# A change to a kernel

A Trainium2 kernel in raw Bass. Each change is traced through the code before it is run; then its result is given, and at the end why.

## The inputs

From the reference program:

~~~python
kernel_name = 'mk_xattn_ffn_d1_seqx_r4_270d4d'
~~~

The reference program's inputs, by name, type and shape:

~~~text
x: float32 [8, 256, 256]
ctx_1024: float32 [8, 256, 256]
L0_xattn_Wi_w: float32 [8, 768]
L0_xattn_Wi_b: float32 [8]
L0_xattn_Wf_w: float32 [8, 768]
L0_xattn_Wf_b: float32 [8]
L0_xattn_gn_w: float32 [256]
L0_xattn_gn_b: float32 [256]
L0_ffn_ln_gamma: float32 [256]
L0_ffn_ln_beta: float32 [256]
L0_ffn_mu: float32 [256, 16, 16]
L0_ffn_scale: float32 [1]
L0_ffn_w1: float32 [16, 256, 64]
L0_ffn_b1: float32 [16, 64]
L0_ffn_w2: float32 [16, 64, 256]
L0_ffn_b2: float32 [16, 256]
~~~

## The kernel

This version passes the check below. Parts that the changes do not touch are left out, as marked.

~~~python
from contextlib import ExitStack
import numpy as np
import concourse.bass as bass
from concourse import mybir
F32 = mybir.dt.float32
F32R = mybir.dt.float32r
ALU = mybir.AluOpType
ACT = mybir.ActivationFunctionType
AX = mybir.AxisListType
P = 128
TAU = 32.0 ** 0.5
LN_EPS = 1e-5
NORM_FLOOR_SQ = 1e-24
NEG_BIG = -3.0e38
def xattn_ffn(nc, x, ctx_in, Wi_w, Wi_b, Wf_w, Wf_b, gn_w, gn_b,
              ln_gamma, ln_beta, mu, scale, w1, b1, w2, b2, out):
    NB, SEQ, D = x.shape
    H = Wi_w.shape[0]
    HD = D // H
    V1 = HD + 1
    NC = SEQ // P
    NT = NB * NC
    _, E, S = mu.shape
    HID = w1.shape[2]
    ES = E * S
    DC = D // P
    EC = ES // P
    EP = E // 2
    BH = NB * H
    HPC = P // HD
    EPC = P // S
    assert NC == 2 and DC == 2 and EC == 2 and H == 8 and HID == 64 and NB * S == P
    with ExitStack() as stack:
        def sb(name, shape, dt=F32):
            return stack.enter_context(nc.sbuf_tensor(name, shape, dt))
        def sem(name):
            return stack.enter_context(nc.semaphore(name))
        X = sb("X", [P, NT, D])
        CX = [sb("C0", [P, NB, D]), sb("C1", [P, NB, D])]
        D0 = sb("D0", [P, NC * H * P])
        DEC = [D0[:].rearrange("p (c h i) -> p c h i", c=NC, h=H),
               CX[1][:].rearrange("p b d -> p (b d)").rearrange("p (c h i) -> p c h i", c=NC, h=H)]
        SIN = [v.rearrange("p c h i -> p (c h i)").rearrange("p (e b s) -> p e b s", e=E, b=NB) for v in DEC]
        VE = sb("VE", [P, NT, H, V1])
        ECT = VE[:].rearrange("p t h v -> p (t h v)")[:, 0:NB * EC * SEQ].rearrange(
            "p (b k n) -> p b k n", b=NB, k=EC)
        Q = sb("Q", [P, NT, D])
        QKT = sb("QKT", [P, NT, 2 * DC, P])
        flat = QKT[:].rearrange("p t k n -> p (t k n)")
        W = NC * D
        XN = flat[:, 0:6 * W].rearrange("p (u c d) -> p u c d", u=6, c=NC)
        XNT = flat[:, 6 * W:8 * W].rearrange("p (u k n) -> p u k n", u=2, k=DC)
        LSB = flat[:, 8 * W:10 * W].rearrange("p (u c e) -> p u c e", u=2, c=NC)
        ECB = flat[:, 10 * W:12 * W].rearrange("p (u c e) -> p u c e", u=2, c=NC)
        EDT = flat[:, 12 * W:14 * W].rearrange("p (u k n) -> p u k n", u=2, k=EC)
        ED = flat[:, 14 * W:16 * W].rearrange("p (u c e) -> p u c e", u=2, c=NC)
        SOT = flat[:, 0:8 * W].rearrange("p (k b e s) -> p k b e s", k=DC, b=NB, e=E)
# ... lines 58 to 70 stand in the diff
        GNW = sb("GNW", [P, D])
        GNB = sb("GNB", [P, D])
        GAM = sb("GAM", [P, D])
        BET = sb("BET", [P, D])
        SCL = sb("SCL", [P, 1])
        BG = sb("BG", [P, 1])
        WW = sb("WW", [2 * H, 3 * D])
        WTA = sb("WTA", [P, 6, 2 * H])
        WZ = sb("WZ", [P, 4, 2 * BH + BH - H])
        B1L = sb("B1L", [EP, P])
        B1 = sb("B1", [P, EP])
        B2R = sb("B2R", [P, EC, D])
        W1 = sb("W1", [P, DC, E, HID])
        W2 = sb("W2", [P, EP, D])
        MU = sb("MU", [P, DC, ES])
        MUN = sb("MUN", [P, ES])
        ST = sb("ST", [P, NT, 6])
        MV = sb("MV", [P, NT, 2])
# ... lines 89 to 94 left out
        LF = sb("LF", [BH, SEQ])
        LS = sb("LS", [BH, SEQ])
        CS = sb("CS", [BH, SEQ])
        G = sb("G", [BH, SEQ])
        M = sb("M", [BH, SEQ])
        NM = sb("NM", [BH, SEQ])
        CM = sb("CM", [BH, SEQ])
        ROWS = sb("ROWS", [BH, 4, P])
        TT = sb("TT", [P, 4, BH])
        EK = sb("EK", [P, 2, H, HD])
        KVS = sb("KVS", [P, 2, HPC * V1])
        HT1 = sb("HT1", [P, H, V1])
        HB = sb("HB", [P, 2, NC, H, V1])
# ... lines 108 to 116 stand in the diff
        DM = sb("DM", [P, NB, EC])
        DS = sb("DS", [P, NB, EC])
        DR = sb("DR", [P, NB, EC])
        PS = stack.enter_context(nc.psum_tensor("PS", [P, 8, 512], F32))
        x_in = [sem(f"x_in{b}") for b in range(NB)]
        c_in = [sem(f"c_in{b}") for b in range(NB)]
# ... lines 123 to 134 stand in the diff
        musq = sem("musq")
        mu_sum = sem("mu_sum")
        mu_max = sem("mu_max")
        mu_sqrt = sem("mu_sqrt")
        mu_step = sem("mu_step")
# ... lines 140 to 159 left out
        tok_rows = sem("tok_rows")
        split = sem("split")
        rowsT_ps = sem("rowsT_ps")
# ... lines 163 to 169 stand in the diff
        kv_ps = sem("kv_ps")
        kv_sb = sem("kv_sb")
        ho_ps = sem("ho_ps")
        ho_sb = sem("ho_sb")
        hd_ps = sem("hd_ps")
# ... lines 175 to 189 left out
        xg_sb = sem("xg_sb")
        xn_sb = sem("xn_sb")
        ss_sb = sem("ss_sb")
        rn_step = sem("rn_step")
        rn_sb = sem("rn_sb")
        xnT_ps = sem("xnT_ps")
        xnT_sb = sem("xnT_sb")
        l_ps = sem("l_ps")
        l_sb = sem("l_sb")
        rowmax_sb = sem("rowmax_sb")
        ec_sb = sem("ec_sb")
        lT_ps = sem("lT_ps")
        colmax_sb = sem("colmax_sb")
        edt_sb = sem("edt_sb")
        edt_step = sem("edt_step")
        edt_n = sem("edt_n")
        edT_ps = sem("edT_ps")
        ed_sb = sem("ed_sb")
        ecT_ps = sem("ecT_ps")
        ecT_sb = sem("ecT_sb")
        rc_sb = sem("rc_sb")
        slot_ps = sem("slot_ps")
        slot_sb = sem("slot_sb")
# ... lines 213 to 215 left out
        soa_sb = sem("soa_sb")
        sov_sb = sem("sov_sb")
        soT_ps = sem("soT_ps")
# ... lines 219 to 226 stand in the diff
                return v.partition_broadcast(n)
            def tok(a, b):
                return a[b].rearrange("(c p) d -> p c d", p=P)
            def load(b):
                sp.dma_start(X[:, NC * b:NC * b + NC, :], tok(x, b)).then_inc(x_in[b], 16)
                for c in range(NC):
                    sp.dma_start(CX[c][:, b, :], ctx_in[b, c * P:(c + 1) * P, :]).then_inc(c_in[b], 16)
            load(0)
            sp.dma_start(WW[0:H, :], Wi_w).then_inc(w_in, 16)
            sp.dma_start(WW[H:2 * H, :], Wf_w).then_inc(w_in, 16)
            sp.dma_start(B1L[:], b1.rearrange("(p q) h -> p (q h)", q=2)).then_inc(w_in, 16)
            load(1)
# ... lines 239 to 252 stand in the diff
                head_copies(b)
            sp.dma_start(GNW[:], bc(gn_w)).then_inc(vec_in, 16)
            sp.dma_start(GNB[:], bc(gn_b)).then_inc(vec_in, 16)
            sp.dma_start(GAM[:], bc(ln_gamma)).then_inc(vec_in, 16)
            sp.dma_start(BET[:], bc(ln_beta)).then_inc(vec_in, 16)
            sp.dma_start(SCL[:], bc(scale)).then_inc(vec_in, 16)
            sp.wait_ge(rows_one, 2)
            sp.wait_ge(split, 4)
            for b in range(NB):
                if b >= 1:
                    sp.wait_ge(arg_ps, 4 * b)
                for a in range(2):
                    sp.dma_start(MROW[a:a + 1].bitcast(F32), MHL[H * b:H * b + H, a, :].bitcast(F32)).then_inc(rows_in, 16)
# ... lines 266 to 284 left out
        def _(pool):
# ... lines 286 to 291 left out
            def residual(b):
                xb = X[:, NC * b:NC * b + NC, :]
                pool.tensor_tensor(xb, xb, GNB[:].unsqueeze(1).to_broadcast([P, NC, D]), ALU.add).then_inc(xb_sb, 1)
# ... lines 295 to 299 left out
            pool.affine_select(out=ident[:], in_=ident[:], compare_op=ALU.is_equal, fill=0.0, base=0,
                               pattern=[[-1, P]], channel_multiplier=1).then_inc(consts, 1)
            pool.wait_ge(consts, 3)
            pool.memset(VE[:, :, :, HD:V1], 1.0).then_inc(ve_ones, 1)
            for b in range(NB):
# ... lines 305 to 309 left out
                if b == 0:
                    pool.memset(QZ[:, 0], 0.0).then_inc(qz_zero, 1)
                    pool.wait_ge(mu_in, 16)
                    pool.tensor_tensor(MUQ, MU[:], MU[:], ALU.mult).then_inc(musq, 1)
                if b == 1:
                    pool.memset(QZ[:, 1], 0.0).then_inc(qz_zero, 1)
# ... lines 316 to 318 left out
            bm = blockmask[:].rearrange("p (r v) -> p r v", r=HPC)
            pool.affine_select(out=bm, in_=bm, compare_op=ALU.is_ge, fill=0.0, base=0,
                               pattern=[[-HD, HPC], [0, V1]], channel_multiplier=1).then_inc(const_step, 1)
# ... lines 322 to 327 stand in the diff
            pool.wait_ge(vec_in, 16 * NVEC)
            for b in range(NB // 2):
                residual(b)
            def ev(b):
                if b == 0:
                    pool.wait_ge(rowsT_sb, 1)
                if b >= 2:
# ... lines 335 to 375 stand in the diff
                pool.wait_ge(rn_step, 2 * b + 1)
                pool.tensor_tensor(SS[:, b, 2], SS[:, b, 1], neghalf[:, 0:NC], ALU.pow).then_inc(rn_step, 1)
                pool.wait_ge(rn_step, 2 * b + 2)
                pool.tensor_tensor(SS[:, b, 3], SS[:, b, 2], SCL[:].to_broadcast([P, NC]), ALU.mult).then_inc(rn_sb, 1)
# ... lines 380 to 395 stand in the diff
                act.wait_ge(qk_ps, t + 1)
                act.copy(QKT[:, t].rearrange("p k n -> p (k n)"), PS[:, t % 2, :]).then_inc(qk_sb, 1)
            qk_copy(0)
# ... lines 399 to 403 left out
            for t in range(4, NT):
                qk_copy(t)
            act.wait_ge(row_step, 2)
            act.activation(EF[:], NA[:], ACT.Exp).then_inc(sig_e, 1)
# ... lines 408 to 412 left out
            act.activation(ROWS[:, 0:2, :], CM[:].rearrange("r (c i) -> r c i", c=NC), ACT.Exp,
                           scale=-1.0).then_inc(tok_rows, 1)
            def decay(b, lo, hi):
                for k in range(4 * b + lo, 4 * b + hi):
# ... lines 417 to 420 left out
                    if b >= 2:
                        act.wait_ge(hd_ps, 2 * (b - 2) + 2)
                    act.activation(DEC[b % 2][:, c, 4 * half:4 * half + 4, :],
                                   PS[:, 4 + k % 2, :].rearrange("p (h i) -> p h i", h=4),
                                   ACT.Exp).then_inc(dec_sb, 1)
            def h0(b):
                act.wait_ge(hd_ps, 2 * b + 1)
                if b >= 2:
                    act.wait_ge(nrm_sb, b - 1)
                act.copy(HB[:, b % 2, 0], PS[:, 6, 0:H * V1].rearrange("p (h v) -> p h v", h=H)).then_inc(h0_sb, 1)
            def squares(b):
                act.wait_ge(h1_sb, b + 1)
                act.wait_ge(h0_sb, b + 1)
# ... lines 434 to 439 stand in the diff
                    decay(b + 1, 0, 2)
# ... lines 441 to 494 stand in the diff
                    lsb(k - 1)
            for h in range(2):
                act.wait_ge(hpb_sb, h + 1)
                if h == 0:
                    act.wait_ge(hs_zero, 1)
                for q in range(2):
                    rows = slice(q * HID, q * HID + HID)
                    act.activation(HSZ[rows, 4 * h:4 * h + 4, q, :], HPB[rows, 4 * h:4 * h + 4, :],
                                   ACT.Gelu).then_inc(hid_sb, 1)
            for k in range(DC):
                act.wait_ge(so_ps, 2 * k + 2)
                for g in range(2):
                    act.copy(SOT[:, k, :, 4 * g:4 * g + 4, :].rearrange("p b e s -> p e b s"),
                             PS[:, (2 + 4 * k + g) % 8, :].rearrange("p (e b s) -> p e b s", e=4, b=NB)).then_inc(soa_sb, 1)
        @block.tensor
        def _(pe):
            pe.wait_ge(consts, 3)
            def qk_transposes(t):
# ... lines 513 to 519 left out
                for k in range(DC):
                    tr = pe.transpose(PS[:, t % 2, (DC + k) * P:(DC + k + 1) * P], CX[c][:, b, k * P:(k + 1) * P], ident[:])
                tr.then_inc(qk_ps, 1)
            def gates(b):
                pe.wait_ge(qk_sb, NC * (b + 1))
                for k in range(4):
                    mm = pe.matmul(PS[:, 2, 0:SEQ], WZ[:, k, BH - H - H * b:BH - H - H * b + 2 * BH],
# ... lines 527 to 539 left out
            for k in range(DC):
                mm = pe.matmul(PS[:, 3, 0:ES], ones[:], MUQ[:, k], start=(k == 0), stop=(k == DC - 1))
# ... lines 542 to 549 left out
            def args(b, lo, hi):
                if lo == 0:
                    pe.wait_ge(rows_in, 64 * (b + 1))
                for k in range(4 * b + lo, 4 * b + hi):
                    c, half = (k // 2) % 2, k % 2
                    if k >= 2:
# ... lines 556 to 569 stand in the diff
                    if c == 1:
                        pe.wait_ge(row_step, 5)
                if b >= 1:
# ... lines 573 to 579 stand in the diff
                if b == 0:
                    pe.wait_ge(ve_sb, NT)
                    pe.wait_ge(ve_ones, 1)
                if b >= 1:
                    pe.wait_ge(ho_sb, b)
                for hh in range(H // HPC):
                    mm = pe.matmul(PS[:, 7, hh * HPC * V1:(hh + 1) * HPC * V1],
                                   EK[:, b % 2, hh * HPC:(hh + 1) * HPC, :],
                                   VE[:, NC * b, hh * HPC:(hh + 1) * HPC, :].rearrange("p h v -> p (h v)"),
                                   start=True, stop=True)
                mm.then_inc(kv_ps, 1)
            def apply(b):
                pe.wait_ge(kv_sb, b + 1)
                for hh in range(H // HPC):
                    mm = pe.matmul(PS[:, 7, hh * HPC * V1:(hh + 1) * HPC * V1], QKT[:, NC * b + 1, hh, :],
                                   KVS[:, hh, :], start=True, stop=True)
                mm.then_inc(ho_ps, 1)
            def pv(b, c):
                pe.wait_ge(c_sb, NC * b + c + 1)
                if c == 1:
                    pe.wait_ge(h0_sb, b + 1)
                elif b >= 1:
                    pe.wait_ge(h1_sb, b)
                for h in range(H):
# ... lines 604 to 609 stand in the diff
                tr = pe.transpose(PS[:, 5, i * BH:(i + 1) * BH], ROWS[:, i, :], ident[0:BH, 0:BH])
            tr.then_inc(rowsT_ps, 1)
            args(0, 0, 4)
            scores(0, 1)
            state(0)
            for b in range(NB):
                more = b + 1 < NB
                if more:
                    args(b + 1, 0, 2)
# ... lines 619 to 624 stand in the diff
                pv(b, 1)
# ... lines 626 to 695 stand in the diff
                if 2 <= k <= NB + 1:
                    p_lT(k - 2)
                if 4 <= k <= NB + 3:
                    p_slot(k - 4)
            pe.wait_ge(slot_sb, DC * NB)
            pe.wait_ge(moe_in, 16 * (DC + 2 + EC * EPC))
            for e in range(E):
                q, p = e % 2, e // 2
                for k in range(DC):
                    mm = pe.matmul(PS[q * HID:(q + 1) * HID, p // 4, (p % 4) * P:(p % 4 + 1) * P], W1[:, k, e, :],
                                   SIN[k][:, e].rearrange("p b s -> p (b s)"), start=(k == 0), stop=(k == DC - 1))
                if e % 8 == 7:
                    mm.then_inc(hid_ps, 1)
            for k in range(DC):
                for p in range(EP):
                    if k == 0 and p % 4 == 0:
                        pe.wait_ge(hid_sb, 2 * (p // 4) + 2)
                    mm = pe.matmul(PS[:, (2 + 4 * k + p // 2) % 8, (p % 2) * 2 * P:(p % 2 + 1) * 2 * P],
# ... lines 714 to 719 left out
            def soT(b):
                if b >= 2:
                    pe.wait_ge(so_sb, b - 1)
                for k in range(EC):
                    for c in range(DC):
                        tr = pe.transpose(PS[:, 2 + b % 2, k * D + c * P:k * D + (c + 1) * P],
                                          SOT[:, c, b, k * EPC:(k + 1) * EPC, :].rearrange("p e s -> p (e s)"), ident[:])
                tr.then_inc(soT_ps, 1)
            def comb(b):
# ... lines 729 to 731 left out
                for c in range(NC):
                    for k in range(EC):
                        mm = pe.matmul(PS[:, 4 + b % 2, c * D:(c + 1) * D], ECT[:, b, k, c * P:(c + 1) * P],
# ... lines 735 to 742 left out
        def _(dve):
# ... lines 744 to 768 left out
            def norm(b):
                dve.wait_ge(ln_rs, b + 1)
                for t in (NC * b, NC * b + 1):
                    dve.tensor_scalar(Q[:, t], X[:, t], MV[:, t, 0:1], RS[:, t:t + 1],
                                      ALU.subtract, ALU.mult).then_inc(q_sb, 1)
# ... lines 774 to 776 left out
            for b in range(NB):
                norm(b)
# ... lines 779 to 783 left out
                if b == 2:
                    dve.wait_ge(mu_sum, 1)
                    dve.tensor_scalar(MUN[:], PS[:, 3, 0:ES], NORM_FLOOR_SQ, None, ALU.max).then_inc(mu_max, 1)
            dve.wait_ge(mu_sqrt, 1)
            dve.reciprocal(MUN[:], MUN[:]).then_inc(mu_step, 1)
# ... lines 789 to 795 stand in the diff
                                     op1=ALU.min).then_inc(row_step, 1)
            dve.wait_ge(sig_l, 1)
# ... lines 798 to 800 left out
            dve.tensor_tensor_scan(CS[:], ones[0:BH, 0:1].to_broadcast([BH, SEQ]), LS[:], 0.0,
                                   ALU.mult, ALU.add).then_inc(row_step, 1)
            dve.wait_ge(row_step, 4)
            dve.scalar_tensor_tensor(out=G[:], in0=PS[0:BH, 2, 0:SEQ], scalar=BG[0:BH, 0:1], in1=CS[:], op0=ALU.add,
# ... lines 805 to 817 left out
            dve.tensor_copy(TT[:].rearrange("p r n -> p (r n)"), PS[:, 5, 0:4 * BH]).then_inc(rowsT_sb, 1)
            def kv(b):
                dve.wait_ge(kv_ps, b + 1)
                if b == 0:
                    dve.wait_ge(const_step, 4)
                if b >= 1:
                    dve.wait_ge(ho_ps, b)
                dve.tensor_tensor(KVS[:], PS[:, 7, 0:H * V1].rearrange("p (k v) -> p k v", k=2),
                                  blockmask[:].unsqueeze(1).to_broadcast([P, 2, HPC * V1]), ALU.mult).then_inc(kv_sb, 1)
# ... lines 827 to 833 stand in the diff
            def h1(b):
                u = b % 2
                f = TT[:, 3, H * b:H * b + H].unsqueeze(2).to_broadcast([P, H, V1])
                dve.wait_ge(ho_ps, b + 1)
                if b >= 1:
                    dve.wait_ge(h1_sb, b)
                dve.tensor_tensor(HT1[:], PS[:, 7, 0:H * V1].rearrange("p (h v) -> p h v", h=H), f,
                                  ALU.mult).then_inc(ho_sb, 1)
                dve.wait_ge(hd_ps, 2 * b + 2)
                dve.wait_ge(ho_sb, b + 1)
                dve.tensor_tensor(HB[:, u, 1], PS[:, 6, 0:H * V1].rearrange("p (h v) -> p h v", h=H), HT1[:],
                                  ALU.add).then_inc(h1_sb, 1)
            def sm(b, i):
                return SM[:, b % 2, i].rearrange("p (c h) -> p c h", c=NC)
            def post_a(b):
                u, st, n = b % 2, post_step, 8 * b
                rs = HB[:, u, :, :, HD]
                dve.wait_ge(h1_sb, b + 1)
                dve.wait_ge(h0_sb, b + 1)
                dve.scalar_tensor_tensor(out=sm(b, 1), in0=rs, scalar=-1.0, in1=rs, op0=ALU.mult,
                                         op1=ALU.max).then_inc(st, 1)
                dve.wait_ge(st, n + 1)
                dve.scalar_tensor_tensor(out=sm(b, 2), in0=TT[:, 0:2, H * b:H * b + H], scalar=TAU, in1=sm(b, 1),
                                         op0=ALU.mult, op1=ALU.max).then_inc(st, 1)
                dve.wait_ge(st, n + 2)
                dve.tensor_scalar(SM[:, u, 2], SM[:, u, 2], TAU * 1e-6, None, ALU.add).then_inc(st, 1)
                dve.wait_ge(st, n + 3)
                dve.reciprocal(SM[:, u, 3], SM[:, u, 2]).then_inc(st, 1)
                dve.wait_ge(st, n + 4)
                dve.tensor_tensor(SM[:, u, 4], SM[:, u, 3], SM[:, u, 3], ALU.mult).then_inc(st, 1)
                dve.wait_ge(sq_sb, b + 1)
                dve.tensor_reduce(sm(b, 5), SQ[:], AX.X, ALU.add).then_inc(st, 1)
                dve.wait_ge(st, n + 6)
                dve.scalar_tensor_tensor(out=SM[:, u, 6], in0=SM[:, u, 5], scalar=1.0 / HD, in1=SM[:, u, 4],
                                         op0=ALU.mult, op1=ALU.mult).then_inc(st, 1)
            def post_b(b):
                u, st, n = b % 2, post_step, 8 * b
                dve.wait_ge(gn_rs, b + 1)
                dve.tensor_tensor(SM[:, u, 9], SM[:, u, 8], SM[:, u, 3], ALU.mult).then_inc(st, 1)
                dve.wait_ge(st, n + 8)
                fac = sm(b, 9).unsqueeze(3).to_broadcast([P, NC, H, HD]).rearrange("p c h v -> p (c h) v")
                dve.tensor_tensor(NRM[:, u].rearrange("p c (h v) -> p (c h) v", h=H),
                                  HB[:, u, :, :, 0:HD].rearrange("p c h v -> p (c h) v"), fac, ALU.mult).then_inc(nrm_sb, 1)
                dve.wait_ge(nrm_sb, b + 1)
                dve.tensor_tensor(NRM[:, u], NRM[:, u], GNW[:].unsqueeze(1).to_broadcast([P, NC, D]),
                                  ALU.mult).then_inc(gw_sb, 1)
                dve.wait_ge(gw_sb, b + 1)
                dve.wait_ge(xb_sb, b + 1)
                if b == 0:
# ... lines 883 to 899 stand in the diff
                    dve.bn_stats(ST[:, t], Q[:, t]).then_inc(l_st, 1)
                for t in (NC * b, NC * b + 1):
                    dve.wait_ge(l_st, t + 1)
                    dve.bn_aggr(MV[:, t], ST[:, t]).then_inc(l_mv, 1)
                dve.wait_ge(l_mv, NC * (b + 1))
                dve.tensor_scalar(SS[:, b, 4], MV[:, NC * b:NC * b + NC, 1], 1.0 + LN_EPS, LN_EPS * LN_EPS,
# ... lines 906 to 916 stand in the diff
                dve.tensor_reduce(SS[:, b, 7], LSB[:, b % 2], AX.X, ALU.max, negate=True).then_inc(rowmax_sb, 1)
            def colmax(b):
                dve.wait_ge(lT_ps, b + 1)
                dve.tensor_reduce(DM[:, b], PS[:, 2, :].rearrange("p (k n) -> p k n", k=EC), AX.X, ALU.max,
                                  negate=True).then_inc(colmax_sb, 1)
            def dnorm(b):
                dve.wait_ge(edt_sb, EC * (b + 1))
                dve.reciprocal(DR[:, b], DS[:, b]).then_inc(edt_step, 1)
                dve.wait_ge(edt_step, b + 1)
                for k in range(EC):
                    dve.tensor_scalar(EDT[:, b % 2, k], EDT[:, b % 2, k], DR[:, b, k:k + 1], None,
                                      ALU.mult).then_inc(edt_n, 1)
            def ecT(b):
                dve.wait_ge(ecT_ps, b + 1)
                dve.tensor_copy(ECT[:, b].rearrange("p k n -> p (k n)"), PS[:, 4, :]).then_inc(ecT_sb, 1)
            def edc(b):
                dve.wait_ge(edT_ps, b + 1)
# ... lines 934 to 957 stand in the diff
                dve.wait_ge(hid_ps, h + 1)
                dve.tensor_tensor(HPB[:, 4 * h:4 * h + 4, :], PS[:, h, :].rearrange("p (e n) -> p e n", e=4),
                                  B1[:, 4 * h:4 * h + 4].unsqueeze(2).to_broadcast([P, 4, P]), ALU.add).then_inc(hpb_sb, 1)
            for k in range(DC):
# ... lines 962 to 1004 left out
~~~

## The check

Each version is built for the chip and then run in the instruction-level simulator with its race detector on. The run must end, and the outputs must be finite and agree with the reference within bounds. A version can fail by a data race, a semaphore race, a deadlock, NaN or inf, wrong values, a read of memory that it has not written, or a refusal by the build. The simulator fills memory that was never written with NaN and refuses most reads of bytes that still belong to an earlier tile. The race detector takes semaphore waits and drains, with what follows from them, as order. Queue order serves between TensorE's matmuls and transposes, except in the row-tile case below; on another engine it does not order a compute instruction's write after an earlier compute instruction's read, whatever the distance. It also counts as data races, when nothing orders them, two engines on one PSUM bank and 32-partition quadrant, reads included; two matmuls from different row tiles of one tiling mode into one bank and quadrant; and two Pool instructions in which different Q7 cores both read or both write the same 16 partitions, the cores being counted from each operand's start partition. A wait on an engine's compute instruction covers its earlier compute instructions. Most reads of SBUF or PSUM bytes last written under another tensor's name are refused, padding included.

## Change 1, to the kernel above

~~~diff
--- before.py
+++ after.py
@@ -58,13 +58,16 @@
         SO = flat[:, 8 * W:10 * W].rearrange("p (u k d) -> p u k d", u=2, k=EC)
         Y = flat[:, 10 * W:12 * W].rearrange("p (u c d) -> p u c d", u=2, c=NC)
         HPB = flat[:, 12 * W:14 * W].rearrange("p (e n) -> p e n", e=EP)
-        QZ = sb("QZ", [P, 2, NC, DC, HPC, P])
-        HSZ = QZ[:, 0].rearrange("p c k r i -> p (c k r i)").rearrange("p (e q n) -> p e q n", e=EP, q=2)
+        QZ = sb("QZ", [P, 2, HPC, NC, DC, P])
+        HSZ = QZ[:, 0].rearrange("p r c k i -> p (r c k i)").rearrange("p (e q n) -> p e q n", e=EP, q=2)
+        XNQ = QZ[:, 1].rearrange("p r c k i -> p (r c k i)").rearrange("p (u c d) -> p u c d", u=4, c=NC)
         MROW = sb("MROW", [4, H, SEQ], F32R)
         GROW = sb("GROW", [4, H, SEQ], F32R)
         MHL = sb("MHL", [BH, 2, SEQ], F32R)
         GHL = sb("GHL", [BH, 2, SEQ], F32R)
         ident = sb("ident", [P, P])
+        identr = sb("identr", [P, P], F32R)
+        late = sb("late", [P, P], F32R)
         ones = sb("ones", [P, P])
         blockmask = sb("blockmask", [P, HPC * V1])
         neghalf = sb("neghalf", [P, NC * H])
@@ -108,9 +111,8 @@
         SQ = sb("SQ", [P, NC, H, HD])
         SM = sb("SM", [P, 2, 10, NC * H])
         NRM = sb("NRM", [P, 2, NC, D])
-        XH = NRM
         MUQ = NRM[:, 0]
-        JNK = SQ[:, 0].rearrange("p h v -> p (h v)")
+        JNK = sb("JNK", [P, D])
         SS = sb("SS", [P, NB, 8, NC])
         RC = sb("RC", [P, NB, NC])
         RCI = sb("RCI", [P, NB, NC])
@@ -123,12 +125,14 @@
         w_in = sem("w_in")
         mu_in = sem("mu_in")
         vec_in = sem("vec_in")
+        bias_in = sem("bias_in")
         moe_in = sem("moe_in")
         rows_in = sem("rows_in")
         qz_in = [sem("qz_in0"), sem("qz_in1")]
         y_out = [sem("y_out0"), sem("y_out1")]
         consts = sem("consts")
         const_step = sem("const_step")
+        late_step = sem("late_step")
         wT_ps = sem("wT_ps")
         wt_step = sem("wt_step")
         b1_sb = sem("b1_sb")
@@ -163,7 +167,6 @@
         rowsT_sb = sem("rowsT_sb")
         arg_ps = sem("arg_ps")
         dec_sb = sem("dec_sb")
-        dec_mask = sem("dec_mask")
         s_ps = sem("s_ps")
         c_sb = sem("c_sb")
         ek_sb = sem("ek_sb")
@@ -219,8 +222,10 @@
         so_sb = sem("so_sb")
         y_ps = sem("y_ps")
         y_sb = sem("y_sb")
+        def xnb(b):
+            return XN[:, b] if b < 6 else XNQ[:, b - 6]
         block = stack.enter_context(nc.Block())
-        NVEC = 2 * NB + 5
+        NVEC = 5
         @block.sync
         def _(sp):
             def bc(v, n=P):
@@ -239,14 +244,13 @@
             sp.dma_start(MU[:], mu.rearrange("(k p) e s -> p k (e s)", p=P)).then_inc(mu_in, 16)
             for b in range(2, NB):
                 load(b)
+            for g, v in ((0, Wi_b), (1, Wf_b)):
+                for b in range(NB):
+                    sp.dma_start(BG[g * BH + H * b:g * BH + H * b + H, 0:1], v.unsqueeze(1)).then_inc(bias_in, 16)
             def head_copies(b):
                 for i in range(HPC):
                     rows = slice(HD * i, HD * i + HD)
-                    for c in range(NC):
-                        sp.dma_start(QZ[rows, b % 2, c, :, i, :], QKT[rows, NC * b + c, 0:DC, :]).then_inc(qz_in[b % 2], 16)
-            for g, v in ((0, Wi_b), (1, Wf_b)):
-                for b in range(NB):
-                    sp.dma_start(BG[g * BH + H * b:g * BH + H * b + H, 0:1], v.unsqueeze(1)).then_inc(vec_in, 16)
+                    sp.dma_start(QZ[rows, b % 2, i], QKT[rows, NC * b:NC * b + NC, 0:DC, :]).then_inc(qz_in[b % 2], 16)
             sp.wait_ge(qz_zero, 2)
             for b in range(2):
                 sp.wait_ge(qk_sb, NC * (b + 1))
@@ -322,6 +326,13 @@
             pool.wait_ge(const_step, 3)
             pool.affine_select(out=bm, in_=bm, compare_op=ALU.is_gt, fill=0.0, base=HD,
                                pattern=[[HD, HPC], [0, V1]], channel_multiplier=-1).then_inc(const_step, 1)
+            pool.memset(JNK[:, 0:P], 0.0).then_inc(late_step, 1)
+            pool.tensor_copy(identr[:], ident[:]).then_inc(late_step, 1)
+            pool.wait_ge(late_step, 2)
+            pool.affine_select(out=JNK[:, 0:P], in_=JNK[:, 0:P], compare_op=ALU.is_ge, fill=-1e30, base=0,
+                               pattern=[[1, P]], channel_multiplier=-1).then_inc(late_step, 1)
+            pool.wait_ge(late_step, 3)
+            pool.tensor_copy(late[:], JNK[:, 0:P]).then_inc(late_step, 1)
             pool.memset(MROW[:].bitcast(F32), 1.0).then_inc(rows_one, 1)
             pool.memset(GROW[:].bitcast(F32), 1.0).then_inc(rows_one, 1)
             pool.wait_ge(q_sb, NT)
@@ -335,41 +346,18 @@
                     pool.wait_ge(kv_ps, b - 1)
                 e = TT[:, 2, H * b:H * b + H].unsqueeze(2).to_broadcast([P, H, HD])
                 pool.tensor_tensor(EK[:, b % 2], CX[0][:, b].rearrange("p (h v) -> p h v", h=H), e, ALU.mult).then_inc(ek_sb, 1)
-            def masks(b):
-                for c in range(NC):
-                    pool.wait_ge(dec_sb, 4 * b + 2 * c + 2)
-                    d = DEC[b % 2][:, c]
-                    pool.affine_select(out=d, in_=d, compare_op=ALU.is_ge, fill=0.0, base=0,
-                                       pattern=[[0, H], [1, P]], channel_multiplier=-1).then_inc(dec_mask, 1)
             def head_rs(b):
                 u = b % 2
                 pool.wait_ge(post_step, 8 * b + 7)
                 pool.tensor_scalar(SM[:, u, 7], SM[:, u, 6], 1.0, LN_EPS, ALU.mult, ALU.add).then_inc(gn_var, 1)
                 pool.wait_ge(gn_var, b + 1)
                 pool.tensor_tensor(SM[:, u, 8], SM[:, u, 7], neghalf[:], ALU.pow).then_inc(gn_rs, 1)
-            ev(0)
-            for b in range(NB + 1):
-                if b < NB:
-                    masks(b)
-                    if b + 1 < NB:
-                        ev(b + 1)
-                if b >= 1:
-                    head_rs(b - 1)
-                if 1 <= b <= NB // 2:
-                    residual(NB // 2 + b - 1)
             def affine(b):
-                u = b % 2
+                xn = xnb(b)
                 pool.wait_ge(xh_sb, NC * (b + 1))
-                if b >= 6:
-                    pool.wait_ge(slot_ps, b - 5)
-                if b == 0:
-                    pool.wait_ge(hd_ps, 2 * NB)
-                    pool.wait_ge(ho_ps, NB)
-                pool.tensor_tensor(XN[:, b % 6], XH[:, u], GAM[:].unsqueeze(1).to_broadcast([P, NC, D]),
-                                   ALU.mult).then_inc(xg_sb, 1)
+                pool.tensor_tensor(xn, xn, GAM[:].unsqueeze(1).to_broadcast([P, NC, D]), ALU.mult).then_inc(xg_sb, 1)
                 pool.wait_ge(xg_sb, b + 1)
-                pool.tensor_tensor(XN[:, b % 6], XN[:, b % 6], BET[:].unsqueeze(1).to_broadcast([P, NC, D]),
-                                   ALU.add).then_inc(xn_sb, 1)
+                pool.tensor_tensor(xn, xn, BET[:].unsqueeze(1).to_broadcast([P, NC, D]), ALU.add).then_inc(xn_sb, 1)
             def norm(b):
                 pool.wait_ge(ss_sb, NC * (b + 1))
                 pool.tensor_scalar(SS[:, b, 1], SS[:, b, 0], NORM_FLOOR_SQ, 0.0, ALU.max, ALU.add).then_inc(rn_step, 1)
@@ -380,16 +368,24 @@
             def lnrs(b):
                 pool.wait_ge(l_var, b + 1)
                 pool.tensor_tensor(SS[:, b, 6], SS[:, b, 4], neghalf[:, 0:NC], ALU.pow).then_inc(l_rs, 1)
-            lnrs(0)
-            affine(0)
-            lnrs(1)
+            ev(0)
+            ev(1)
+            for b in range(1, NB + 1):
+                head_rs(b - 1)
+                if b + 1 < NB:
+                    ev(b + 1)
+                if 2 <= b < NB:
+                    affine(b - 2)
+                if 3 <= b:
+                    norm(b - 3)
+                if b <= NB // 2:
+                    residual(NB // 2 + b - 1)
+                lnrs(b - 1)
             pool.memset(HSZ, 0.0).then_inc(hs_zero, 1)
-            for k in range(NB):
-                if k + 1 < NB:
-                    affine(k + 1)
-                norm(k)
-                if k + 2 < NB:
-                    lnrs(k + 2)
+            affine(NB - 2)
+            norm(NB - 2)
+            affine(NB - 1)
+            norm(NB - 1)
         @block.scalar
         def _(act):
             def qk_copy(t):
@@ -434,6 +430,49 @@
                 if b >= 1:
                     act.wait_ge(post_step, 8 * (b - 1) + 6)
                 act.activation(SQ[:], HB[:, b % 2, :, :, 0:HD], ACT.Square).then_inc(sq_sb, 1)
+            def sqn(b):
+                act.wait_ge(xn_sb, b + 1)
+                for c in range(NC):
+                    if b or c:
+                        act.wait_ge(ss_sb, NC * b + c)
+                    act.activation(JNK[:], xnb(b)[:, c], ACT.Square, accum_out=SS[:, b, 0, c:c + 1]).then_inc(ss_sb, 1)
+            def xnt(b):
+                act.wait_ge(xnT_ps, b + 1)
+                if b == 0:
+                    act.wait_ge(ho_ps, 4)
+                if b >= 2:
+                    act.wait_ge(l_ps, b - 1)
+                act.copy(XNT[:, b % 2].rearrange("p k n -> p (k n)"), PS[:, 0, :]).then_inc(xnT_sb, 1)
+            def lsb(b):
+                act.wait_ge(l_ps, b + 1)
+                act.wait_ge(rn_sb, b + 1)
+                if b == 0:
+                    act.wait_ge(ho_ps, NB)
+                if b >= 2:
+                    act.wait_ge(lT_ps, b - 1)
+                for c in range(NC):
+                    act.activation(LSB[:, b % 2, c], PS[:, 1, c * ES:(c + 1) * ES], ACT.Copy,
+                                   scale=SS[:, b, 3, c:c + 1]).then_inc(l_sb, 1)
+            def ecb(b):
+                act.wait_ge(rowmax_sb, b + 1)
+                if b >= 2:
+                    act.wait_ge(ecT_ps, b - 1)
+                for c in range(NC):
+                    act.activation(ECB[:, b % 2, c], LSB[:, b % 2, c], ACT.Exp, bias=SS[:, b, 7, c:c + 1],
+                                   accum_out=RC[:, b, c:c + 1]).then_inc(ec_sb, 1)
+            def edt(b):
+                act.wait_ge(colmax_sb, b + 1)
+                if b >= 2:
+                    act.wait_ge(edT_ps, b - 1)
+                for k in range(EC):
+                    act.activation(EDT[:, b % 2, k], PS[:, 2, k * SEQ:(k + 1) * SEQ], ACT.Exp,
+                                   bias=DM[:, b, k:k + 1], accum_out=DS[:, b, k:k + 1]).then_inc(edt_sb, 1)
+            def slot(b):
+                act.wait_ge(slot_ps, b + 1)
+                if b == 0:
+                    act.wait_ge(hd_ps, 2 * NB)
+                for k in range(DC):
+                    act.copy(SIN[k][:, :, b, :], PS[:, 5, k * ES:(k + 1) * ES].rearrange("p (e s) -> p e s", e=E)).then_inc(slot_sb, 1)
             decay(0, 0, 4)
             for b in range(NB):
                 if b + 1 < NB:
@@ -441,54 +480,20 @@
                 h0(b)
                 if b + 1 < NB:
                     decay(b + 1, 2, 4)
+                if b == NB - 1:
+                    xnt(0)
                 squares(b)
-            def sqn(b):
-                act.wait_ge(xn_sb, b + 1)
-                for c in range(NC):
-                    if b or c:
-                        act.wait_ge(ss_sb, NC * b + c)
-                    act.activation(JNK[:], XN[:, b % 6, c], ACT.Square, accum_out=SS[:, b, 0, c:c + 1]).then_inc(ss_sb, 1)
-            def xnt(b):
-                act.wait_ge(xnT_ps, b + 1)
-                if b >= 2:
-                    act.wait_ge(l_ps, b - 1)
-                act.copy(XNT[:, b % 2].rearrange("p k n -> p (k n)"), PS[:, 0, :]).then_inc(xnT_sb, 1)
-            def lsb(b):
-                act.wait_ge(l_ps, b + 1)
-                act.wait_ge(rn_sb, b + 1)
-                if b >= 2:
-                    act.wait_ge(lT_ps, b - 1)
-                for c in range(NC):
-                    act.activation(LSB[:, b % 2, c], PS[:, 1, c * ES:(c + 1) * ES], ACT.Copy,
-                                   scale=SS[:, b, 3, c:c + 1]).then_inc(l_sb, 1)
-            def ecb(b):
-                act.wait_ge(rowmax_sb, b + 1)
-                if b >= 2:
-                    act.wait_ge(ecT_ps, b - 1)
-                for c in range(NC):
-                    act.activation(ECB[:, b % 2, c], LSB[:, b % 2, c], ACT.Exp, bias=SS[:, b, 7, c:c + 1],
-                                   accum_out=RC[:, b, c:c + 1]).then_inc(ec_sb, 1)
-            def edt(b):
-                act.wait_ge(colmax_sb, b + 1)
-                if b >= 2:
-                    act.wait_ge(edT_ps, b - 1)
-                for k in range(EC):
-                    act.activation(EDT[:, b % 2, k], PS[:, 2, k * SEQ:(k + 1) * SEQ], ACT.Exp,
-                                   bias=DM[:, b, k:k + 1], accum_out=DS[:, b, k:k + 1]).then_inc(edt_sb, 1)
-            def slot(b):
-                act.wait_ge(slot_ps, b + 1)
-                if b == 0:
-                    act.wait_ge(hd_ps, 2 * NB)
-                for k in range(DC):
-                    act.copy(SIN[k][:, :, b, :], PS[:, 5, k * ES:(k + 1) * ES].rearrange("p (e s) -> p e s", e=E)).then_inc(slot_sb, 1)
+                if 3 <= b:
+                    sqn(b - 3)
             for k in range(NB + 5):
                 if 3 <= k <= NB + 2:
                     edt(k - 3)
                 if 2 <= k <= NB + 1:
                     ecb(k - 2)
-                if k < NB:
+                if 1 <= k < NB:
                     xnt(k)
-                    sqn(k)
+                if k <= 2:
+                    sqn(k + NB - 3)
                 if 5 <= k:
                     slot(k - 5)
                 if 1 <= k <= NB:
@@ -556,14 +561,18 @@
                         pe.wait_ge(dec_sb, k - 1)
                     elif k == 1:
                         pe.wait_ge(rowsT_sb, 1)
+                    if k == 0:
+                        pe.wait_ge(late_step, 4)
+                    pe.matmul(PS[:, 4 + k % 2, :].rearrange("p (j i) -> p j i", j=4), identr[:],
+                              late[:].unsqueeze(1).to_broadcast([P, 4, P]), start=True, stop=False)
                     for j in range(4):
                         h = 4 * half + j
                         mm = pe.matmul(PS[:, 4 + k % 2, j * P:(j + 1) * P], GROW[0:4, h, c * P:(c + 1) * P],
-                                       MROW[0:4, h, c * P:(c + 1) * P], start=True, stop=True)
+                                       MROW[0:4, h, c * P:(c + 1) * P], start=False, stop=(j == 3))
                     mm.then_inc(arg_ps, 1)
             def scores(b, c):
                 if c == 0:
-                    pe.wait_ge(qz_in[b % 2], 16 * HPC * NC * (b // 2 + 1))
+                    pe.wait_ge(qz_in[b % 2], 16 * HPC * (b // 2 + 1))
                 if b == 0:
                     pe.wait_ge(qk_sb, NT)
                     pe.wait_ge(mu_max, 1)
@@ -573,7 +582,7 @@
                     pe.wait_ge(c_sb, NC * (b - 1) + c + 1)
                 for hh in range(DC):
                     mm = pe.matmul(PS[:, 2 * c + hh, :], QKT[:, NC * b + c, DC + hh, :],
-                                   QZ[:, b % 2, c, hh].rearrange("p r i -> p (r i)"), start=True, stop=True)
+                                   QZ[:, b % 2, :, c, hh, :], start=True, stop=True)
                 mm.then_inc(s_ps, 1)
             def state(b):
                 pe.wait_ge(ek_sb, b + 1)
@@ -604,6 +613,67 @@
                     mm = pe.matmul(PS[:, 6, h * V1:(h + 1) * V1], DEC[b % 2][:, c, h, :], VE[:, NC * b + c, h, :],
                                    start=True, stop=True)
                 mm.then_inc(hd_ps, 1)
+            def p_xnT(b):
+                pe.wait_ge(xn_sb, b + 1)
+                if b >= 1:
+                    pe.wait_ge(xnT_sb, b)
+                if b == 0:
+                    pe.wait_ge(c_sb, NT - 1)
+                    pe.wait_ge(mu_step, 2)
+                for k in range(DC):
+                    for c in range(NC):
+                        tr = pe.transpose(PS[:, 0, k * SEQ + c * P:k * SEQ + (c + 1) * P],
+                                          xnb(b)[:, c, k * P:(k + 1) * P], ident[:])
+                tr.then_inc(xnT_ps, 1)
+            def p_l(b):
+                pe.wait_ge(xnT_sb, b + 1)
+                if b >= 1:
+                    pe.wait_ge(l_sb, NC * b)
+                for c in range(NC):
+                    for k in range(DC):
+                        mm = pe.matmul(PS[:, 1, c * ES:(c + 1) * ES], XNT[:, b % 2, k, c * P:(c + 1) * P], MU[:, k],
+                                       start=(k == 0), stop=(k == DC - 1))
+                mm.then_inc(l_ps, 1)
+            def p_lT(b):
+                pe.wait_ge(l_sb, NC * (b + 1))
+                if b == 0:
+                    pe.wait_ge(c_sb, NT)
+                if b >= 1:
+                    pe.wait_ge(edt_sb, EC * b)
+                for k in range(EC):
+                    for c in range(NC):
+                        tr = pe.transpose(PS[:, 2, k * SEQ + c * P:k * SEQ + (c + 1) * P],
+                                          LSB[:, b % 2, c, k * P:(k + 1) * P], ident[:])
+                tr.then_inc(lT_ps, 1)
+            def p_ecT(b):
+                pe.wait_ge(ec_sb, NC * (b + 1))
+                if b == 0:
+                    pe.wait_ge(dec_sb, 4 * NB)
+                if b >= 1:
+                    pe.wait_ge(ecT_sb, b)
+                for k in range(EC):
+                    for c in range(NC):
+                        tr = pe.transpose(PS[:, 4, k * SEQ + c * P:k * SEQ + (c + 1) * P],
+                                          ECB[:, b % 2, c, k * P:(k + 1) * P], ident[:])
+                tr.then_inc(ecT_ps, 1)
+            def p_edT(b):
+                pe.wait_ge(edt_n, EC * (b + 1))
+                if b >= 1:
+                    pe.wait_ge(ed_sb, b)
+                for c in range(NC):
+                    for k in range(EC):
+                        tr = pe.transpose(PS[:, 3, c * ES + k * P:c * ES + (k + 1) * P],
+                                          EDT[:, b % 2, k, c * P:(c + 1) * P], ident[:])
+                tr.then_inc(edT_ps, 1)
+            def p_slot(b):
+                pe.wait_ge(ed_sb, b + 1)
+                if b >= 1:
+                    pe.wait_ge(slot_sb, DC * b)
+                for k in range(DC):
+                    for c in range(NC):
+                        mm = pe.matmul(PS[:, 5, k * ES:(k + 1) * ES], xnb(b)[:, c, k * P:(k + 1) * P], ED[:, b % 2, c],
+                                       start=(c == 0), stop=(c == NC - 1))
+                mm.then_inc(slot_ps, 1)
             scores(0, 0)
             pe.wait_ge(tok_rows, 3)
             for i in range(4):
@@ -619,6 +689,8 @@
                 pv(b, 0)
                 if more:
                     scores(b + 1, 0)
+                else:
+                    p_xnT(0)
                 apply(b)
                 if more:
                     args(b + 1, 2, 4)
@@ -626,70 +698,12 @@
                 if more:
                     scores(b + 1, 1)
                     state(b + 1)
-            def p_xnT(b):
-                pe.wait_ge(xn_sb, b + 1)
-                if b >= 1:
-                    pe.wait_ge(xnT_sb, b)
-                if b == 0:
-                    pe.wait_ge(c_sb, NT)
-                    pe.wait_ge(dec_sb, 4 * NB)
-                    pe.wait_ge(mu_step, 2)
-                for k in range(DC):
-                    for c in range(NC):
-                        tr = pe.transpose(PS[:, 0, k * SEQ + c * P:k * SEQ + (c + 1) * P],
-                                          XN[:, b % 6, c, k * P:(k + 1) * P], ident[:])
-                tr.then_inc(xnT_ps, 1)
-            def p_l(b):
-                pe.wait_ge(xnT_sb, b + 1)
-                if b >= 1:
-                    pe.wait_ge(l_sb, NC * b)
-                for c in range(NC):
-                    for k in range(DC):
-                        mm = pe.matmul(PS[:, 1, c * ES:(c + 1) * ES], XNT[:, b % 2, k, c * P:(c + 1) * P], MU[:, k],
-                                       start=(k == 0), stop=(k == DC - 1))
-                mm.then_inc(l_ps, 1)
-            def p_lT(b):
-                pe.wait_ge(l_sb, NC * (b + 1))
-                if b >= 1:
-                    pe.wait_ge(edt_sb, EC * b)
-                for k in range(EC):
-                    for c in range(NC):
-                        tr = pe.transpose(PS[:, 2, k * SEQ + c * P:k * SEQ + (c + 1) * P],
-                                          LSB[:, b % 2, c, k * P:(k + 1) * P], ident[:])
-                tr.then_inc(lT_ps, 1)
-            def p_ecT(b):
-                pe.wait_ge(ec_sb, NC * (b + 1))
-                if b >= 1:
-                    pe.wait_ge(ecT_sb, b)
-                for k in range(EC):
-                    for c in range(NC):
-                        tr = pe.transpose(PS[:, 4, k * SEQ + c * P:k * SEQ + (c + 1) * P],
-                                          ECB[:, b % 2, c, k * P:(k + 1) * P], ident[:])
-                tr.then_inc(ecT_ps, 1)
-            def p_edT(b):
-                pe.wait_ge(edt_n, EC * (b + 1))
-                if b >= 1:
-                    pe.wait_ge(ed_sb, b)
-                for c in range(NC):
-                    for k in range(EC):
-                        tr = pe.transpose(PS[:, 3, c * ES + k * P:c * ES + (k + 1) * P],
-                                          EDT[:, b % 2, k, c * P:(c + 1) * P], ident[:])
-                tr.then_inc(edT_ps, 1)
-            def p_slot(b):
-                pe.wait_ge(ed_sb, b + 1)
-                if b >= 1:
-                    pe.wait_ge(slot_sb, DC * b)
-                for k in range(DC):
-                    for c in range(NC):
-                        mm = pe.matmul(PS[:, 5, k * ES:(k + 1) * ES], XN[:, b % 6, c, k * P:(k + 1) * P], ED[:, b % 2, c],
-                                       start=(c == 0), stop=(c == NC - 1))
-                mm.then_inc(slot_ps, 1)
             for k in range(NB + 5):
                 if 4 <= k <= NB + 3:
                     p_edT(k - 4)
                 if 3 <= k <= NB + 2:
                     p_ecT(k - 3)
-                if k < NB:
+                if 1 <= k < NB:
                     p_xnT(k)
                 if 1 <= k <= NB:
                     p_l(k - 1)
@@ -789,7 +803,7 @@
             dve.wait_ge(mu_step, 1)
             dve.tensor_tensor(MU[:], MU[:], MUN[:].unsqueeze(1).to_broadcast([P, DC, ES]), ALU.mult).then_inc(mu_step, 1)
             dve.wait_ge(gate_ps, NB)
-            dve.wait_ge(vec_in, 16 * NVEC)
+            dve.wait_ge(bias_in, 16 * 2 * NB)
             dve.tensor_scalar(FS[:], PS[BH:2 * BH, 2, 0:SEQ], BG[BH:2 * BH, 0:1], None, ALU.add).then_inc(row_step, 1)
             dve.wait_ge(row_step, 1)
             dve.scalar_tensor_tensor(out=NA[:], in0=FS[:], scalar=-1.0, in1=FS[:], op0=ALU.mult,
@@ -827,7 +841,7 @@
             def cmul(b):
                 for c in range(NC):
                     dve.wait_ge(s_ps, NC * b + c + 1)
-                    dve.wait_ge(dec_mask, NC * b + c + 1)
+                    dve.wait_ge(dec_sb, 4 * b + 2 * c + 2)
                     d = DEC[b % 2][:, c].rearrange("p h i -> p (h i)")
                     dve.tensor_tensor(d, PS[:, 2 * c:2 * c + 2, :].rearrange("p k n -> p (k n)"),
                                       d, ALU.mult).then_inc(c_sb, 1)
@@ -883,17 +897,6 @@
                     dve.wait_ge(qk_ps, NT)
                 dve.tensor_tensor(Q[:, NC * b:NC * b + NC, :], NRM[:, u], X[:, NC * b:NC * b + NC, :],
                                   ALU.add).then_inc(x1_sb, 1)
-            kv(0)
-            cmul(0)
-            for b in range(NB):
-                h1(b)
-                if b + 1 < NB:
-                    kv(b + 1)
-                    cmul(b + 1)
-                if b >= 1:
-                    post_b(b - 1)
-                post_a(b)
-            post_b(NB - 1)
             def lstats(b):
                 dve.wait_ge(x1_sb, b + 1)
                 for t in (NC * b, NC * b + 1):
@@ -906,11 +909,11 @@
                                   ALU.mult, ALU.add).then_inc(l_var, 1)
             def lnorm(b):
                 dve.wait_ge(l_rs, b + 1)
-                if b >= 2:
-                    dve.wait_ge(xg_sb, b - 1)
+                if b < 6:
+                    dve.wait_ge(ho_ps, b // 2 + 1)
                 for c in range(NC):
                     t = NC * b + c
-                    dve.tensor_scalar(XH[:, b % 2, c], Q[:, t], MV[:, t, 0:1], SS[:, b, 6, c:c + 1],
+                    dve.tensor_scalar(xnb(b)[:, c], Q[:, t], MV[:, t, 0:1], SS[:, b, 6, c:c + 1],
                                       ALU.subtract, ALU.mult).then_inc(xh_sb, 1)
             def rowmax(b):
                 dve.wait_ge(l_sb, NC * (b + 1))
@@ -934,24 +937,37 @@
                 if b >= 2:
                     dve.wait_ge(slot_ps, b - 1)
                 dve.tensor_copy(ED[:, b % 2].rearrange("p c e -> p (c e)"), PS[:, 3, :]).then_inc(ed_sb, 1)
-            lstats(0)
-            lnorm(0)
-            lstats(1)
-            for k in range(NB + 5):
+            kv(0)
+            cmul(0)
+            for b in range(NB):
+                h1(b)
+                if b + 1 < NB:
+                    kv(b + 1)
+                    cmul(b + 1)
+                if b >= 1:
+                    post_b(b - 1)
+                post_a(b)
+                if b >= 2:
+                    lnorm(b - 2)
+                if b >= 1:
+                    lstats(b - 1)
+            for k in range(1, NB + 5):
                 if 3 <= k <= NB + 2:
                     dnorm(k - 3)
                 if 4 <= k <= NB + 3:
                     edc(k - 4)
                 if 3 <= k <= NB + 2:
                     ecT(k - 3)
-                if k + 1 < NB:
-                    lnorm(k + 1)
-                if k + 2 < NB:
-                    lstats(k + 2)
                 if 2 <= k <= NB + 1:
                     colmax(k - 2)
                 if 1 <= k <= NB:
                     rowmax(k - 1)
+                if k == 1:
+                    post_b(NB - 1)
+                    lnorm(NB - 2)
+                    lstats(NB - 1)
+                if k == 2:
+                    lnorm(NB - 1)
             dve.wait_ge(ec_sb, NT)
             dve.reciprocal(RCI[:], RC[:]).then_inc(rc_sb, 1)
             for h in range(2):
~~~

### Trace

1. The hunks, in diff order.
 - QZ is reordered to `[P, 2, HPC, NC, DC, P]`; HSZ follows; XNQ overlays `QZ[:, 1]`; F32R tiles `identr` and `late` are new.
 - XH goes; JNK becomes its own `[P, D]` tile.
 - `bias_in` and `late_step` are added, `dec_mask` is removed; `xnb` is new and NVEC becomes 5.
 - SP: bias loads go onto `bias_in`; head copies become one DMA per head row group.
 - Pool: builds `identr` and `late`; `masks` goes; affine works in place on `xnb(b)`; affine, norm and lnrs move into the head loop.
 - ACT: `sqn(0..4)` and `xnt(0)` enter the head loop; the tail gets `sqn(k + NB - 3)` for k <= 2.
 - PE: `args` first writes a mask matmul into bank 4 or 5; scores read the new QZ; `p_xnT(0)` moves into the last head trip; start waits of the later stages change.
 - DVE: gates wait on `bias_in`; cmul on `dec_sb`; `lnorm` writes `xnb(b)`; lnorm and lstats move into the head loop; the tail starts at k = 1.

2. Sizes. DC = NC = EC = 2 and P = 128 give D = SEQ = ES = 256; H = 8 gives HD = 32 and HPC = 4. W = 512, and the input shapes give EP = 8, E = 16, S = 16, NB = 8, NT = 16. `QZ[:, 1]` holds 4*2*2*128 = 2048 floats, and XNQ's 4*2*256 is also 2048. New SBUF is JNK 1024 + identr 512 + late 512 = 2048 bytes per partition; the full total cannot be formed because declarations are left out, and the growth is small.

3. Does QZ still hold the same operand? The DMA writes `QZ[rows, b % 2, i]` from `[c, k, n]`, and scores read `QZ[:, b % 2, :, c, hh, :]`, which is r by i, 512 columns. Each batch now raises `qz_in` by 4*16, matching `16 * HPC * (b // 2 + 1)`. Closed.

4. Is the additive mask right? `late` is 0 where i - p >= 0 and -1e30 elsewhere; `identr` transposed times it reproduces the row index as p, the same triangle as the removed `pattern=[[0, H], [1, P]]`. The full-bank matmul has `start=True`, and the four K = 4 matmuls have `start=False`. By the Trainium skill's PSUM page, a matmul without first_mm adds where the bit is set, and the first one set all 512 columns. Exp of about -1e30 is 0. `late_step` 4 is Pool's last build step, and PE waits for it at k == 0. The memset of JNK is ordered before affine_select by `late_step` 2, and the result before the copy by 3. Closed.

5. Are the biases counted? 2*8 DMAs of 16 give 256, and DVE waits `16 * 2 * NB` = 256. The remaining vectors are GNW, GNB, GAM, BET and SCL: 5 = NVEC. Closed.

6. Does lnorm overwrite live QKT? XN[b] covers exactly `QKT[:, b]`, which belongs to batch b // 2. `dve.wait_ge(ho_ps, b // 2 + 1)` follows `apply(b // 2)`, and scores of that batch precede it on PE; the head copies were awaited by those scores through `qz_in`. For b = 6 and 7, QZ[:, 1] is last read by scores(7), and DVE passed `s_ps` 16 in cmul(7). XNT is QKT 6 and 7, batch 3; `act.wait_ge(ho_ps, 4)` covers it. LSB is batch 4, covered by `ho_ps` 8. Closed.

7. Does early `p_xnT(0)` hit bank 0? `c_sb` NT - 1 = 15 is cmul(7), c = 0, the last reader of banks 0 and 1. Bank 2 waits `c_sb` 16 in p_lT(0), bank 4 waits `dec_sb` 32 in p_ecT(0). Closed.

8. Does the head loop run through? Middle trip b = 3. DVE: h1(3), kv(4), cmul(4), post_b(2), post_a(3), lnorm(1), lstats(2). Pool trip 3: head_rs(2) needs post_a(2), from DVE trip 2; ev(4); affine(1) needs lnorm(1); norm(0) needs sqn(0), ACT trip 3 after squares(3), which needs h1(3); lnrs(2) needs lstats(2). kv(4) needs ev(4), which sits before affine(1), so it does not wait on lnorm(1). sqn(0) needs affine(0), Pool trip 2. No cycle here. Last trip b = 7: DVE runs h1(7), post_b(6), post_a(7), lnorm(5), lstats(6). ACT runs h0(7), xnt(0), squares(7), sqn(4). PE's `p_xnT(0)` needs only xn_sb 1, and pv(7, 1) needs h0(7), placed before xnt(0). It closes.

9. Tail state. `xh_sb` is 12 after lnorm(0..5). Pool trip 7 ran affine(5); trip 8 runs head_rs(7), norm(5) and lnrs(7); then the HSZ memset and affine(6). ACT k = 0: sqn(5), satisfied by affine(5). norm(5) follows it.

10. ACT k = 1, in code order: `xnt(k)` = xnt(1), then `sqn(k + NB - 3)` = sqn(6), then `lsb(k - 1)` = lsb(0). sqn(6) does `act.wait_ge(xn_sb, b + 1)` = 7. Who supplies the seventh? Only affine(6), which waits `xh_sb` NC*7 = 14, that is lnorm(6). Pool is also behind lnrs(7), which waits `l_var` 8 from lstats(7).

11. DVE tail k = 1: dnorm, edc, ecT and colmax are all guarded out. `if 1 <= k <= NB: rowmax(k - 1)` runs rowmax(0) first, and only then `post_b(NB - 1)`, `lnorm(NB - 2)`, `lstats(NB - 1)`. rowmax(0) does `dve.wait_ge(l_sb, NC * (b + 1))` = 2. Who raises `l_sb`? The printed source is lsb on ACT, first lsb(0).

12. So could lsb(0) come earlier? ACT's head loop contains xnt(0) and sqn(0..4), not lsb; the k = 0 tail trip has no lsb under `1 <= k`. ACT issues lsb(0) only after sqn(6). The cycle: ACT sqn(6) waits xn_sb 7; Pool affine(6) waits DVE lnorm(6) (and lnrs(7) waits DVE lstats(7)); DVE sits at rowmax(0) waiting l_sb 2; lsb(0) sits behind sqn(6) on ACT. ACT is a strict FIFO by the Trainium skill's TensorE page, and a wait blocks its own stream. No count can be met otherwise: xn_sb stays 6, l_sb stays 0.

13. Remaining places, briefly: the HSZ memset follows lnrs(7), which implies scores(6) finished; JNK writes by ACT come after Pool's build through `late_step`, PE and `xn_sb`. No race found on the path before the stop.

14. Weighing: data, PSUM and values all close in the printed lines. The cycle ACT, Pool, DVE in the tail at k = 1 is independent of timing and certain on every schedule. The run is expected to hang there.

Verdict before the run: it deadlocks (chance of passing: 3 in 100).

### Result

The version deadlocked.

~~~text
DeadlockException: Deadlock detected!
simulate(): machine quiescent with 37 timeline(s) still parked — deadlock:
  core 0 I-1515: parked on SemWait { wait: SyncWait { sync_type: semaphore, id: 194, ant_name: Some("l_sb"), wait_mode: sem_ge_imm, wait_value: Some(2), wait_reg: None }, receive_overhead_ns: 29 }
  core 0 I-204: parked on SemWait { wait: SyncWait { sync_type: semaphore, id: 217, ant_name: Some("y_sb"), wait_mode: sem_ge_imm, wait_value: Some(2), wait_reg: None }, receive_overhead_ns: 0 }
  core 0 I-2464: parked on SemWait { wait: SyncWait { sync_type: semaphore, id: 194, ant_name: Some("l_sb"), wait_mode: sem_ge_imm, wait_value: Some(2), wait_reg: None }, receive_overhead_ns: 7 }
[cut]
~~~

## Why change 1 failed

Another version passed the same check. Against the failing version:

~~~diff
--- before.py
+++ after.py
@@ -492,12 +492,14 @@
                     ecb(k - 2)
                 if 1 <= k < NB:
                     xnt(k)
-                if k <= 2:
-                    sqn(k + NB - 3)
+                if k == 0:
+                    sqn(NB - 3)
                 if 5 <= k:
                     slot(k - 5)
                 if 1 <= k <= NB:
                     lsb(k - 1)
+                if 3 <= k <= 4:
+                    sqn(k + NB - 5)
             for h in range(2):
                 act.wait_ge(hpb_sb, h + 1)
                 if h == 0:
~~~

The rule comes from the code: a wait stops its engine's stream until the count is reached, and nothing behind it on that engine can supply the count.

In ACT's first tail trip with `lsb`, k = 1, `if k <= 2: sqn(k + NB - 3)` runs sqn(6) ahead of `lsb(k - 1)`, that is lsb(0). sqn(6) waits for `xn_sb` 7. Only affine(6) raises it to 7. It waits for `xh_sb` 14, which needs lnorm(6), and stands on Pool behind lnrs(7), which waits for lstats(7). On DVE both follow `rowmax(k - 1)` at k = 1. rowmax(0) waits for `l_sb` 2, raised only by lsb(0), so the cycle closes.

The message shows two waits parked on `l_sb` 2. They are likely DVE's rowmax(0) and PE's p_l(1), whose `pe.wait_ge(l_sb, NC * b)` is also 2. The wait on `y_sb` 2 is downstream.

The repair leaves sqn(5) at k = 0 and moves sqn(6) and sqn(7) after `lsb(k - 1)`, through `if 3 <= k <= 4`. By then lsb(0) has run and DVE reaches lnorm(6) and lstats(7). This is a cure. The failing order would hang a chip too (not run): the Trainium skill's page on debugging hangs lists an unsatisfiable set of semaphore waits as a cause.

The trace in hindsight. The forecast was right, by the right cause. Steps 10 to 12 decided it: `xn_sb` stays at 6 after affine(0..5), `xh_sb` at 12, and `l_sb` at 0, with ACT, Pool and DVE each waiting on the next. Step 8 says that `p_xnT(0)` needs only `xn_sb` 1, but the code also makes it wait for `c_sb` 15 and `mu_step` 2, both met by then. The passing version differs only in where sqn(6) and sqn(7) stand, so the other accesses closed in steps 3 to 7 and 13, among them the mask matmul, the overlay of XN on QKT and the early p_xnT(0), stand in a version that passed. No deciding step rested on left-out lines or a guess.

To carry over. When pipeline stages are moved between a head loop and a tail, list each engine's order in the first tail trips, and check that no wait stands ahead of the instruction on its own engine that its supplier is waiting for.
